# A change to a kernel

A Trainium2 kernel in raw Bass. Each change is traced through the code before it is run; then its result is given, and at the end why.

## The inputs

The reference program's inputs, by name, type and shape:

~~~text
x: float32 [8, 1024, 128]
adj: float32 [8, 1024, 1024]
L0_gnn_w_se: float32 [3, 128]
L0_gnn_b_se: float32 [3]
L0_gnn_conv1_w: float32 [128, 128, 1]
L0_gnn_bn1_g: float32 [128]
L0_gnn_bn1_b: float32 [128]
L0_gnn_bn1_m: float32 [128]
L0_gnn_bn1_v: float32 [128]
L0_gnn_conv2_w: float32 [128, 128, 17]
L0_gnn_bn2_g: float32 [128]
L0_gnn_bn2_b: float32 [128]
L0_gnn_bn2_m: float32 [128]
L0_gnn_bn2_v: float32 [128]
L0_gnn_w_msg: float32 [128, 128]
L0_gnn_b_msg: float32 [128]
L0_gnn_w_ih: float32 [384, 256]
L0_gnn_b_ih: float32 [384]
L0_gnn_w_hh: float32 [384, 128]
L0_gnn_b_hh: float32 [384]
~~~

## The kernel

This version passes the check below. Parts that the changes do not touch are left out, as marked.

~~~python
from contextlib import ExitStack
import concourse.bass as bass
from concourse import mybir
F32 = mybir.dt.float32
F32R = mybir.dt.float32r
ALU = mybir.AluOpType
ACT = mybir.ActivationFunctionType
AX = mybir.AxisListType
P = 128
TAPS = 17
PAD = TAPS // 2
GROUPS = -(-TAPS // 3)
FULL = TAPS // 3
EPS = 1e-5
KROWS = 16
ROFF = 32
SOFF = 4
BANK = 512
W_C1 = 0
W_MSG = W_C1 + P
W_SE = W_MSG + P
W_HH = W_SE + SOFF
W_IHC = W_HH + 3 * P
W_IHN = W_IHC + 3 * P
W_C2 = W_IHN + 3 * P
W_RAW = W_C2 + TAPS * P
W_U = [W_C2 + k * GROUPS * P for k in range(4)]
W_ALL = W_U[3] + FULL * P
(G1, B1, M1, V1, G2, B2, M2, V2, BI_R, BI_Z, BI_N, BH_R, BH_Z, BH_N) = range(14)
(SC1, SH1, SC2, SH2, HB_R, HB_Z, HB_N) = range(7)
def build(nc, xT, adjT, w_c1, w_msg, w_se, w_hh, w_ih, w_c2, vec, b_msg, b_se, out):
    B, D, N = xT.shape
    NC = N // P
    HALVES = N // BANK
    SLOTS = 4
    LPB = NC // SLOTS
    T = N // 2
    DW = (N + 2 * PAD - 2) // 2
    with ExitStack() as ctx:
        def sb(name, shape, dt=F32):
            return ctx.enter_context(nc.sbuf_tensor(name, shape, dt))
        def pb(name, shape):
            return ctx.enter_context(nc.psum_tensor(name, shape, F32))
        def sem(name):
            return ctx.enter_context(nc.semaphore(name))
        w_hi = sb("w_hi", [P, W_ALL], F32R)
        w_lo = sb("w_lo", [P, W_ALL], F32R)
        vecs = sb("vecs", [P, 14])
# ... lines 49 to 51 left out
        ident = sb("ident", [P, P])
# ... lines 53 to 73 left out
        n_hi = sb("n_hi", [P, N], F32R)
        n_lo = sb("n_lo", [P, N], F32R)
# ... lines 76 to 81 left out
        gates = sb("gates", [P, N + max(2 * N, W_RAW)])
        w_f = gates[:, N:N + W_RAW]
        g_r = gates[:, 0:N]
        g_z = gates[:, N:2 * N]
        g_n = gates[:, 2 * N:3 * N]
# ... lines 87 to 89 left out
        u2 = x_gate[:, 0:GROUPS * P]
        stats = sb("stats", [P, NC, 6])
# ... lines 92 to 94 left out
        rstd = sb("rstd", [P, NC])
        shift = sb("shift", [P, NC])
        ps_s = pb("ps_s", [P, N])
        ps_n = pb("ps_n", [P, N])
        ps_c = pb("ps_c", [P, N])
        ps_m = pb("ps_m", [P, N])
        CPB = BANK // (P + SOFF)
        def by_node_out(c, a, z):
            ps, c = (ps_m, c) if c < 2 * CPB else (ps_s, c - 2 * CPB)
            at = c // CPB * BANK + c % CPB * (P + SOFF)
            return ps[:, at + a:at + z]
        def by_node_in_m(a, z):
            banks = ps_m[:].rearrange("p (h n) -> p h n", h=2)[:, :, 0:CPB * (P + SOFF)]
# ... lines 108 to 110 left out
            return rest.rearrange("p (c n) -> p c n", n=P + SOFF)[:, :, a:z]
        w_first_in = sem("w_first_in"); w_conv_in = sem("w_conv_in"); w_gates_in = sem("w_gates_in"); v_in = sem("v_in"); x_in = sem("x_in"); xg_in = sem("xg_in")
        adj_in = [sem(f"adj_in{q}") for q in range(SLOTS)]
        y_out_free = sem("y_out_free")
        ident_zero = sem("ident_zero"); ident_set = sem("ident_set")
        w_hi_set = sem("w_hi_set"); w_lo_set = sem("w_lo_set"); w_step = sem("w_step"); se_zero = sem("se_zero")
        consts_set = sem("consts_set"); bn_eps = sem("bn_eps"); bn_rstd = sem("bn_rstd")
        dv_step = sem("dv_step"); dv_set = sem("dv_set"); pads_set = sem("pads_set")
        scores_ready = sem("scores_ready"); nmp_done = sem("nmp_done"); m1_ready = sem("m1_ready"); m2_ready = sem("m2_ready")
        m0_ready = sem("m0_ready"); m3_ready = sem("m3_ready")
        r_ready = sem("r_ready"); z_ready = sem("z_ready"); hn_ready = sem("hn_ready")
        in_ready = sem("in_ready"); conv1_ready = sem("conv1_ready"); by_node_ready = sem("by_node_ready")
        aug_ready = sem("aug_ready"); yT_ready = sem("yT_ready")
# ... lines 124 to 128 left out
        n_act = sem("n_act")
# ... lines 130 to 133 left out
        rn_set = sem("rn_set"); pre_n_set = sem("pre_n_set")
        p_set = sem("p_set"); q_set = sem("q_set"); y_set = sem("y_set"); stats_set = sem("stats_set")
# ... lines 136 to 140 left out
        def runs(eng, batch):
            batch(0, 0, True, False)
            with eng.Fori(0, (B - 2) // 2) as i:
                batch(i * 2 + 1, 1, False, False)
                batch(i * 2 + 2, 0, False, False)
            batch(B - 1, (B - 1) % 2, False, True)
        @block.sync
        def _(sp):
            def load_x(b, p):
                sp.dma_start(x_f[p][:], xT[b]).then_inc(x_in, 16)
# ... lines 151 to 196 left out
        def _(pe):
            def three(outs, w0, w1, rhs_hi, rhs_lo, first, last):
                w_h, w_l = w_hi[:, w0:w1], w_lo[:, w0:w1]
                for lhs, rhs, k in ((w_h, rhs_hi, 0), (w_h, rhs_lo, 1), (w_l, rhs_hi, 2)):
                    for o, r in zip(outs, rhs):
                        mm = pe.matmul(o, lhs, r, start=(first and k == 0), stop=(last and k == 2))
                return mm
            def banks(t, off=0):
                return [t[:, off + h * BANK:off + (h + 1) * BANK] for h in range(HALVES)]
            def scores(b, c):
                if c == 0:
                    pe.wait_ge(operands_set, 2 * (b + 1))
                else:
                    pe.wait_ge(exp_done, b * NC + c)
                for o, r in zip(banks(ps_s), banks(score_r)):
                    mm = pe.matmul(o, score_l[:, c * P:(c + 1) * P], r, start=True, stop=True)
                mm.then_inc(scores_ready, 1)
            def sum_messages(b, p, c, first):
                if c == 0:
                    pe.wait_ge(msg_lo_set, b + 1)
                    if not first:
                        pe.wait_ge(n_lo_set, b)
                pe.wait_ge(a_lo_set, b * NC + c + 1)
                m_h, m_l = (t[p][:, c * P:(c + 1) * P] for t in (msg_hi, msg_lo))
                a_h, a_l = banks(a_hi[c % 2]), banks(a_lo[c % 2])
                for lhs, rhs, k in ((m_h, a_h, 0), (m_h, a_l, 1), (m_l, a_h, 2)):
                    for o, r in zip(banks(ps_n), rhs):
                        mm = pe.matmul(o, lhs, r, start=(c == 0 and k == 0), stop=(c == NC - 1 and k == 2))
                mm.then_inc(nmp_done, 1)
            M2, M1, M3, M0 = (2, 2, 0, GROUPS), (1, 1, 0, GROUPS), (3, 0, 1, FULL), (0, 0, 0, GROUPS)
            conv_passes = [(m, d, at + 3 * g, g, s, g == 0 and s == 0, g == n - 1 and s == 2)
                           for m, d, at, n in (M2, M1, M3, M0) for g in range(n) for s in range(3)]
            conv_until = (12, 13, 15, 22, 36, 42, 56, len(conv_passes))
            bank_of = {1: 0, 2: 1, 0: 0, 3: 1}
            weights_of = {2: 2, 1: 3, 3: 4, 0: 5}
            def conv2(b, n0, n1, first):
                for n in range(n0, n1):
                    m, d, i, g, s, begins, ends = conv_passes[n]
                    if begins:
                        if first:
                            pe.wait_ge(w_lo_set, weights_of[m])
                        if m != 0:
                            pe.wait_ge(d_lo_set[d], b + 1)
                        if m == 2 and not first:
                            pe.wait_ge(c_sum_set[1], b)
                        if m == 1 and not first:
                            pe.wait_ge(c_sum_set[0], b)
                        if m == 3:
                            pe.wait_ge(m2_set, b + 1)
                        if m == 0:
                            pe.wait_ge(ab_set, b + 1)
                    w = (w_lo if s == 2 else w_hi)[:, W_U[m] + g * P:W_U[m] + (g + 1) * P]
                    h = (d_lo if s == 1 else d_hi)[d][:, i % 2, i // 2:i // 2 + T]
                    mm = pe.matmul(ps_c[:, bank_of[m] * T:(bank_of[m] + 1) * T], w, h, start=begins, stop=ends)
                    if ends:
                        mm.then_inc((m0_ready, m1_ready, m2_ready, m3_ready)[m], 1)
            def conv1(n, p, ps):
                pe.wait_ge(x_lo_set, n + 1)
                three(banks(ps), W_C1, W_C1 + P, banks(x_hi[p]), banks(x_lo[p]),
                      True, True).then_inc(conv1_ready, 1)
            def by_node(n, p, left_s):
                for c in range(NC):
# ... lines 259 to 265 left out
            def score_operands(n):
                pe.wait_ge(aug_set, n + 1)
                for c in range(NC):
                    mm = pe.transpose(ps_s[:, c * P:(c + 1) * P], s_aug[:, c, :], ident[:])
                mm.then_inc(aug_ready, 1)
            def gate_hn(g, p):
                for h in range(2):
                    pe.wait_ge(normed[h], g + 1)
                three(banks(ps_m), W_HH + 2 * P, W_HH + 3 * P, banks(x_hi[p]), banks(x_lo[p]),
                      True, True).then_inc(hn_ready, 1)
            def gate_rz(g, p, j, ready):
# ... lines 277 to 285 left out
                three(banks(ps_m), W_IHC + j * P, W_IHC + (j + 1) * P, banks(c_hi), banks(c_lo),
                      False, True).then_inc(ready, 1)
            def gate_r(g, p):
                pe.wait_ge(hn_act, g + 1)
                gate_rz(g, p, 0, r_ready)
            def gate_z(g, p):
                pe.wait_ge(r_act, g + 1)
                gate_rz(g, p, 1, z_ready)
            def gate_in(g):
                pe.wait_ge(z_act, g + 1)
                three(banks(ps_m), W_IHC + 2 * P, W_IHC + 3 * P, banks(c_hi), banks(c_lo), True, False)
                three(banks(ps_m), W_IHN + 2 * P, W_IHN + 3 * P, banks(n_hi), banks(n_lo),
                      False, True).then_inc(in_ready, 1)
            def turn_y(g):
                pe.wait_ge(y_set, g + 1)
                for c in range(NC):
                    mm = pe.transpose(ps_m[:, c * P:(c + 1) * P], g_n[:, c * P:(c + 1) * P], ident[:])
                mm.then_inc(yT_ready, 1)
            def batch(b, p, first, last):
                for c in range(NC):
                    n0, n1 = conv_until[c - 1] if c else 0, conv_until[c]
                    mid = (n0 + n1) // 2
                    if c == 6 and not last:
                        pe.wait_ge(ps_s_left, b + 2)
                    scores(b, c)
                    if c in (1, 2, 3, 5):
                        mid = n0 if c == 5 else n1
                    conv2(b, n0, mid, first)
                    if not first:
                        if c == 0:
                            sum_messages(b - 1, 1 - p, NC - 1, False)
                            gate_hn(b - 1, 1 - p)
                        if c == 1:
                            gate_r(b - 1, 1 - p)
                        if c == 2:
# ... lines 321 to 323 left out
                    if c == 4 and not last:
                        if not first:
                            pe.wait_ge(pre_n_set, b)
                        conv1(b + 1, 1 - p, ps_m)
                    if c == 5 and not last:
# ... lines 329 to 335 left out
                        pe.wait_ge(exp_done, (b + 1) * NC)
                        score_operands(b + 1)
                    conv2(b, mid, n1, first)
                    if c > 0:
                        sum_messages(b, p, c - 1, first)
                if first:
                    pe.wait_ge(w_lo_set, 6)
            pe.wait_ge(ident_set, 1)
            pe.wait_ge(w_lo_set, 1)
            pe.wait_ge(x_lo_set, 1)
            by_node(0, 0, None)
            conv1(0, 0, ps_c)
            pe.wait_ge(ps_s_left, 1)
            score_operands(0)
            pe.wait_ge(h_f_set, 1)
            pe.wait_ge(msg_f_set, 1)
            runs(pe, batch)
            g, p = B - 1, (B - 1) % 2
            x_h, x_l = banks(x_hi[p]), banks(x_lo[p])
            c_h, c_l = banks(c_hi), banks(c_lo)
            pe.wait_ge(exp_done, B * NC)
            three(banks(ps_s), W_HH, W_HH + P, x_h, x_l, True, False)
            gate_hn(g, p)
            sum_messages(g, p, NC - 1, False)
            pe.wait_ge(c_sum_set[0], B)
            pe.wait_ge(c_sum_set[1], B)
            three(banks(ps_c), W_HH + P, W_HH + 2 * P, x_h, x_l, True, False)
            pe.wait_ge(c_lo_set[0], B)
            pe.wait_ge(c_lo_set[1], B)
            three(banks(ps_s), W_IHC, W_IHC + P, c_h, c_l, False, False)
            three(banks(ps_c), W_IHC + P, W_IHC + 2 * P, c_h, c_l, False, False)
            pe.wait_ge(hn_act, B)
            three(banks(ps_m), W_IHC + 2 * P, W_IHC + 3 * P, c_h, c_l, True, False)
            pe.wait_ge(n_lo_set, B)
            for ps, j, ready in ((ps_s, 0, r_ready), (ps_m, 2, in_ready), (ps_c, 1, z_ready)):
                three(banks(ps), W_IHN + j * P, W_IHN + (j + 1) * P, banks(n_hi), banks(n_lo),
                      False, True).then_inc(ready, 1)
            pe.wait_ge(pre_n_set, B)
            turn_y(g)
        @block.scalar
        def _(act):
            def exps(b, c, first):
                if not (first and c < 2):
                    act.wait_ge(a_lo_set, b * NC + c - 1)
                act.wait_ge(scores_ready, b * NC + c + 1)
                act.activation(a_f[c % 2][:], ps_s[:], ACT.Exp, scale=-1.0).then_inc(exp_done, 1)
            def a_high(b, c, first):
                if not (first and c < 2):
                    act.wait_ge(nmp_done, b * NC + c - 1)
                act.wait_ge(masked, b * NC + c + 1)
                act.copy(a_hi[c % 2][:], a_f[c % 2][:]).then_inc(a_hi_set, 1)
            def x_high(n, p, reused):
                act.wait_ge(x_in, 16 * (n + 1))
                if reused:
                    act.wait_ge(z_ready, n - 1)
                act.copy(x_hi[p][:], x_f[p][:]).then_inc(x_hi_set, 1)
            def h_full(n, prev, ps):
                act.wait_ge(conv1_ready, n + 1)
                if prev:
                    act.wait_ge(d_lo_set[0], n)
                act.activation(h_f[:, PAD:PAD + N], ps[:], ACT.Relu, bias=dv[:, SH1:SH1 + 1],
                               scale=dv[:, SC1:SC1 + 1]).then_inc(h_f_set, 1)
            def d_high(n, d, prev):
                act.wait_ge(d_f_set[d], n + 1)
                if prev:
                    act.wait_ge((m0_ready, m1_ready, m2_ready)[d], n)
                act.copy(d_hi[d][:], d_f[:]).then_inc(d_hi_set[d], 1)
# ... lines 403 to 406 left out
            def msg_high(n, p, reused):
                act.wait_ge(msg_f_set, n + 1)
                if reused:
                    act.wait_ge(nmp_done, (n - 1) * NC)
                act.activation(msg_hi[p][:], msg_f, ACT.Relu).then_inc(msg_hi_set, 1)
            def both_operands(n):
                act.wait_ge(aug_ready, n + 1)
                act.copy(score_l[:], ps_s[0:KROWS, :]).then_inc(operands_set, 1)
                act.copy(score_r[:], ps_s[ROFF:ROFF + KROWS, :]).then_inc(operands_set, 1)
            def c_high(n, odd, prev):
                act.wait_ge(c_sum_set[odd], n + 1)
                if not odd:
                    act.wait_ge(c_lo_set[1], n + 1)
                elif prev:
                    act.wait_ge(c_lo_set[0], n)
                    act.wait_ge(in_ready, n)
                act.activation(c_f[:], ab[:, odd, :], ACT.Relu, bias=dv[:, SH2:SH2 + 1]).then_inc(c_f_set, 1)
                act.activation(c_hi[:, odd::2], ab[:, odd, :], ACT.Relu,
                               bias=dv[:, SH2:SH2 + 1]).then_inc(c_hi_set, 1)
            def n_high(n, prev):
                act.wait_ge(nmp_done, (n + 1) * NC)
                if prev:
                    act.wait_ge(in_ready, n)
                act.copy(n_hi[:], ps_n[:]).then_inc(n_hi_set, 1)
            def act_hn(g):
                act.wait_ge(hn_ready, g + 1)
                act.activation(g_n, ps_m[:], ACT.Identity, bias=dv[:, HB_N:HB_N + 1],
                               scale=0.5).then_inc(hn_act, 1)
            def act_r(g, ps):
                act.wait_ge(r_ready, g + 1)
                act.activation(g_r, ps[:], ACT.Tanh, bias=dv[:, HB_R:HB_R + 1],
                               scale=0.5).then_inc(r_act, 1)
            def act_z(g, ps):
                act.wait_ge(z_ready, g + 1)
                act.wait_ge(y_out_free, 16 + 32 * g)
                act.activation(g_z, ps[:], ACT.Tanh, bias=dv[:, HB_Z:HB_Z + 1],
                               scale=0.5).then_inc(z_act, 1)
            def act_n(g):
                act.wait_ge(pre_n_set, g + 1)
                act.activation(g_r, g_r, ACT.Tanh, bias=vecs[:, BI_N:BI_N + 1]).then_inc(n_act, 1)
            def norm_apply(g):
                act.wait_ge(shift_set, g + 1)
                for c in range(NC // 2, NC):
                    ins = act.activation(y_out[:, c, :], ps_m[:, c * P:(c + 1) * P], ACT.Identity,
                                         bias=shift[:, c:c + 1], scale=rstd[:, c:c + 1])
                ins.then_inc(normed[1], 1)
            def batch(b, p, first, last):
                for c in range(NC):
# ... lines 455 to 461 left out
                        msg_high(b + 1, 1 - p, not first)
                    if c == 7 and not last:
                        both_operands(b + 1)
                    a_high(b, c, first)
                    if c == 0 and not first:
                        c_high(b - 1, 0, True)
                    if c == 1:
                        d_high(b, 1, not first)
                        if not first:
                            act_r(b - 1, ps_m)
                    if c == 2:
                        if not first:
                            act_z(b - 1, ps_m)
                        if not last:
                            x_high(b + 1, 1 - p, not first)
                    if c == 3:
                        d_high(b, 0, not first)
                        copy_m2(b)
                    if c == 4 and not last:
                        h_full(b + 1, True, ps_m)
                    if c == 5 and not last:
                        d_high(b + 1, 2, True)
                    if c == 7:
                        if not first:
                            norm_apply(b - 1)
                        c_high(b, 1, not first)
            x_high(0, 0, False)
            msg_high(0, 0, False)
            act.wait_ge(dv_set, 1)
            h_full(0, False, ps_c)
            both_operands(0)
            d_high(0, 2, False)
            runs(act, batch)
            c_high(B - 1, 0, True)
            act_hn(B - 1)
            n_high(B - 1, True)
            act_r(B - 1, ps_s)
            act_z(B - 1, ps_c)
            act_n(B - 1)
            norm_apply(B - 1)
        @block.vector
        def _(dve):
            def mask(b, c):
                dve.wait_ge(exp_done, b * NC + c + 1)
                dve.wait_ge(adj_in[c % SLOTS], 16 * (b * LPB + c // SLOTS + 1))
                dve.tensor_tensor(a_f[c % 2][:], a_f[c % 2][:], adj_ring[:, c % SLOTS, :],
                                  ALU.mult).then_inc(masked, 1)
            def a_low(b, c):
                dve.wait_ge(a_hi_set, b * NC + c + 1)
                dve.tensor_tensor(a_lo[c % 2][:], a_f[c % 2][:], a_hi[c % 2][:].bitcast(F32),
                                  ALU.subtract).then_inc(a_lo_set, 1)
            def messages_and_s(n, prev, gates_before):
                if prev:
                    dve.wait_ge(aug_set, n)
                if gates_before:
                    dve.wait_ge(q_set, n - 1)
                dve.wait_ge(by_node_ready, n + 1)
                m = 2 * CPB
                msg = msg_f.rearrange("p (c d) -> p c d", c=NC)
                dve.tensor_tensor(msg[:, m:, :], by_node_in_s(0, P),
                                  bmsg[:].unsqueeze(1).to_broadcast([P, NC - m, P]), ALU.add)
                dve.tensor_tensor(s_f[:, m:, :], by_node_in_s(P, P + SOFF),
                                  bse[:].unsqueeze(1).to_broadcast([P, NC - m, SOFF]),
                                  ALU.add).then_inc(ps_s_left, 1)
                dve.tensor_tensor(s_f[:, 0:m, :].rearrange("p (h c) k -> p h c k", h=2),
                                  by_node_in_m(P, P + SOFF),
                                  bse[:].unsqueeze(1).unsqueeze(1).to_broadcast([P, 2, CPB, SOFF]),
                                  ALU.add).then_inc(s_f_set, 1)
                dve.tensor_tensor(msg[:, 0:m, :].rearrange("p (h c) d -> p h c d", h=2), by_node_in_m(0, P),
                                  bmsg[:].unsqueeze(1).unsqueeze(1).to_broadcast([P, 2, CPB, P]),
                                  ALU.add).then_inc(msg_f_set, 1)
            def msg_low(n, p):
                dve.wait_ge(msg_hi_set, n + 1)
                dve.scalar_tensor_tensor(out=msg_lo[p][:], in0=msg_f, scalar=0.0,
                                         in1=msg_hi[p][:].bitcast(F32), op0=ALU.max,
                                         op1=ALU.subtract).then_inc(msg_lo_set, 1)
            STEPS = 10
            def score_rows(n):
                def rows(a, z, right=False):
                    o = ROFF if right else 0
                    return s_aug[:, :, o + a:o + z]
                def done(ins, k):
                    ins.then_inc(s_step, 1)
                    return n * STEPS + k
                dve.wait_ge(s_f_set, n + 1)
                done(dve.tensor_tensor(s_sq[:], s_f[:], s_f[:], ALU.mult), 1)
                at_hi = done(dve.tensor_copy(rows(0, 3).bitcast(F32R), s_f[:, :, 0:3]), 2)
                dve.wait_ge(s_step, at_hi)
                at_norm = done(dve.tensor_reduce(s_norm[:], s_sq[:, :, 0:3], AX.X, ALU.add), 3)
                at_lo = done(dve.tensor_tensor(rows(3, 6).bitcast(F32R), s_f[:, :, 0:3], rows(0, 3),
                                               ALU.subtract), 4)
                dve.wait_ge(s_step, at_norm)
                at_qhi = done(dve.tensor_copy(rows(12, 13).bitcast(F32R), s_norm[:]), 5)
                dve.wait_ge(s_step, at_lo)
                done(dve.tensor_copy(rows(6, 12), rows(0, 6)), 6)
                dve.wait_ge(s_step, at_qhi)
                at_qlo = done(dve.tensor_tensor(rows(13, 14).bitcast(F32R), s_norm[:], rows(12, 13),
                                                ALU.subtract), 7)
                done(dve.tensor_scalar(rows(0, 6, True), rows(0, 6), -2.0, None, ALU.mult), 8)
                done(dve.tensor_scalar(rows(6, 9, True), rows(3, 6), -2.0, None, ALU.mult), 9)
                done(dve.tensor_scalar(rows(9, 12, True), rows(0, 3), -2.0, None, ALU.mult), 10)
                dve.wait_ge(s_step, at_qlo)
                dve.tensor_copy(rows(14, 16, True), rows(12, 14)).then_inc(aug_set, 1)
            def add_m1(n):
                dve.wait_ge(m1_ready, n + 1)
                dve.wait_ge(x_m2_set, n + 1)
                dve.scalar_tensor_tensor(out=ab[:], in0=ps_c[:, 0:T].unsqueeze(1).to_broadcast([P, 2, T]),
                                         scalar=dv[:, SC2:SC2 + 1], in1=ab[:],
                                         op0=ALU.mult, op1=ALU.add).then_inc(ab_set, 1)
            def add_m0_or_m3(n, odd):
                dve.wait_ge((m0_ready, m3_ready)[odd], n + 1)
                dve.wait_ge(ab_set, n + 1)
                dve.scalar_tensor_tensor(out=ab[:, odd, :], in0=ps_c[:, odd * T:(odd + 1) * T],
                                         scalar=dv[:, SC2:SC2 + 1], in1=ab[:, odd, :],
                                         op0=ALU.mult, op1=ALU.add).then_inc(c_sum_set[odd], 1)
            def c_even_low(n):
                dve.wait_ge(c_hi_set, 2 * (n + 1))
                dve.tensor_tensor(c_lo[:, 0::2], c_f[:], c_hi[:, 0::2].bitcast(F32),
                                  ALU.subtract).then_inc(c_lo_set[0], 1)
            def n_low(n):
                dve.wait_ge(n_hi_set, n + 1)
                dve.tensor_tensor(n_lo[:], ps_n[:], n_hi[:].bitcast(F32), ALU.subtract).then_inc(n_lo_set, 1)
            def reset_n(g):
                dve.wait_ge(r_act, g + 1)
                dve.scalar_tensor_tensor(out=g_n, in0=g_r, scalar=1.0, in1=g_n, op0=ALU.add,
                                         op1=ALU.mult).then_inc(rn_set, 1)
            def pre_n(g):
                dve.wait_ge(in_ready, g + 1)
                dve.wait_ge(rn_set, g + 1)
                dve.tensor_tensor(g_r, ps_m[:], g_n, ALU.add).then_inc(pre_n_set, 1)
            def blend_x(g):
                dve.wait_ge(z_act, g + 1)
                dve.wait_ge(pre_n_set, g + 1)
                dve.wait_ge(xg_in, 16 * (g + 1))
                dve.scalar_tensor_tensor(out=g_n, in0=g_z, scalar=3.0, in1=x_gate[:], op0=ALU.add,
                                         op1=ALU.mult).then_inc(p_set, 1)
            def blend_n(g):
                dve.wait_ge(n_act, g + 1)
                dve.wait_ge(p_set, g + 1)
                dve.scalar_tensor_tensor(out=g_z, in0=g_z, scalar=-1.0, in1=g_r, op0=ALU.add,
                                         op1=ALU.mult).then_inc(q_set, 1)
            NORM_STEPS = 6
            def norm_stats(g):
                dve.wait_ge(yT_ready, g + 1)
                for c in range(NC):
                    ins = dve.bn_stats(stats[:, c, :], ps_m[:, c * P:(c + 1) * P])
                ins.then_inc(stats_set, 1)
                me, qe, mo, qo = (stats[:, :, k] for k in (1, 2, 4, 5))
                half = P // 2
                dve.wait_ge(stats_set, g + 1)
                dve.tensor_tensor(norm_d[:], me, mo, ALU.subtract).then_inc(norm_step, 1)
                dve.tensor_tensor(norm_m[:], me, mo, ALU.add).then_inc(norm_step, 1)
                dve.tensor_tensor(norm_q[:], qe, qo, ALU.add).then_inc(norm_step, 1)
                dve.wait_ge(norm_step, NORM_STEPS * g + 2)
                dve.tensor_tensor(norm_d[:], norm_d[:], norm_d[:], ALU.mult).then_inc(norm_step, 1)
                dve.tensor_scalar(norm_m[:], norm_m[:], -0.5, None, ALU.mult).then_inc(norm_step, 1)
                dve.wait_ge(norm_step, NORM_STEPS * g + 4)
                dve.scalar_tensor_tensor(out=norm_q[:], in0=norm_d[:], scalar=half / 2, in1=norm_q[:],
                                         op0=ALU.mult, op1=ALU.add).then_inc(norm_step, 1)
                dve.wait_ge(norm_step, NORM_STEPS * g + 6)
                dve.tensor_scalar(rstd[:], norm_q[:], 1.0 / P, 4 * EPS, ALU.mult, ALU.add).then_inc(var_set, 1)
            def norm_apply(g):
                dve.wait_ge(shift_set, g + 1)
                for c in range(NC // 2):
                    ins = dve.tensor_scalar(y_out[:, c, :], ps_m[:, c * P:(c + 1) * P],
                                            rstd[:, c:c + 1], shift[:, c:c + 1], ALU.mult, ALU.add)
                ins.then_inc(normed[0], 1)
            def batch(b, p, first, last):
                for c in range(NC):
                    mask(b, c)
                    if c == 0 and not first:
                        add_m0_or_m3(b - 1, 0)
                        n_low(b - 1)
                    if c == 2 and not first:
                        reset_n(b - 1)
                    if c == 6 and not last:
                        msg_low(b + 1, 1 - p)
                    if c == 7:
                        add_m0_or_m3(b, 1)
                    a_low(b, c)
                    if c == 0 and not first:
                        c_even_low(b - 1)
                    if first and c == 0:
                        split_u(1, u1, 3)
                    if first and c == 1:
                        split_g2(4)
                    if first and c == 2:
                        split_g0(5)
                    if first and c == 3:
                        dve.wait_ge(w_gates_in, 16 * 3)
                        split_weights(W_HH, W_C2, 6)
                    if c == 3 and not first:
                        pre_n(b - 1)
                        blend_x(b - 1)
                    if c == 4:
                        if not first:
                            blend_n(b - 1)
                        add_m1(b)
                    if c == 5 and not last:
                        messages_and_s(b + 1, True, not first)
                        score_rows(b + 1)
                    if c == 6 and not first:
                        norm_stats(b - 1)
                    if c == 7 and not first:
                        norm_apply(b - 1)
            dve.memset(h_f[:, 0:PAD], 0.0)
            dve.memset(h_f[:, PAD + N:], 0.0).then_inc(pads_set, 1)
            dve.memset(s_aug[:], 0.0).then_inc(se_zero, 1)
            dve.wait_ge(se_zero, 1)
            dve.memset(s_aug[:, :, 14:16], 1.0)
            dve.memset(s_aug[:, :, ROFF + 12:ROFF + 14], 1.0)
            dve.memset(bse[:, 3:4], 0.0)
            dve.memset(w_f[:, W_SE + 3:W_SE + 4], 0.0).then_inc(se_zero, 1)
            dve.memset(norm_d[:], 0.0).then_inc(normed[0], 1)
            dve.memset(norm_m[:], 0.0).then_inc(normed[1], 1)
            dve.memset(norm_q[:], 0.0).then_inc(y_out_free, 16)
            def split_weights(w0, w1, k):
                dve.tensor_copy(w_hi[:, w0:w1], w_f[:, w0:w1]).then_inc(w_hi_set, 1)
                dve.wait_ge(w_hi_set, k)
                dve.tensor_tensor(w_lo[:, w0:w1], w_f[:, w0:w1], w_hi[:, w0:w1].bitcast(F32),
                                  ALU.subtract).then_inc(w_lo_set, 1)
            def taps(k, n):
                return w_f[:, W_C2 + k * P:].rearrange("p (g n) -> p g n", n=P)[:, 0:3 * n - 2:3, :]
            def used(w, m, n):
                return w[:, W_U[m]:W_U[m] + n * P].rearrange("p (g n) -> p g n", n=P)
            def sum_taps():
                v1, v2 = (u.rearrange("p (g n) -> p g n", n=P) for u in (u1, u2))
                dve.wait_ge(w_conv_in, 16)
                dve.tensor_tensor(v1[:, 0:FULL, :], taps(0, FULL), taps(2, FULL), ALU.add).then_inc(w_step, 1)
                dve.tensor_copy(v1[:, FULL:, :], taps(0, GROUPS)[:, FULL:, :]).then_inc(w_step, 1)
                dve.wait_ge(w_step, 2)
                dve.tensor_tensor(v2, v1, taps(1, GROUPS), ALU.subtract).then_inc(w_step, 1)
                dve.wait_ge(w_step, 3)
                dve.tensor_tensor(v1, v1, taps(1, GROUPS), ALU.add).then_inc(w_step, 1)
                dve.wait_ge(w_step, 4)
            def split_scaled(hi, lo, src, scale, k):
                dve.tensor_scalar(hi, src, scale, None, ALU.mult).then_inc(w_hi_set, 1)
                dve.wait_ge(w_hi_set, k)
                dve.scalar_tensor_tensor(out=lo, in0=src, scalar=scale, in1=hi.bitcast(F32),
                                         op0=ALU.mult, op1=ALU.subtract).then_inc(w_lo_set, 1)
            def split_u(m, u, k):
                at = slice(W_U[m], W_U[m] + GROUPS * P)
                split_scaled(w_hi[:, at], w_lo[:, at], u, 0.5, k)
            def split_g2(k):
                split_scaled(used(w_hi, 3, FULL), used(w_lo, 3, FULL), taps(2, FULL), -1.0, k)
            def split_g0(k):
                split_scaled(used(w_hi, 0, GROUPS), used(w_lo, 0, GROUPS), taps(0, GROUPS), 1.0, k)
            dve.wait_ge(se_zero, 2)
            dve.wait_ge(w_first_in, 16 * 3)
            split_weights(W_C1, W_SE + SOFF, 1)
            dve.wait_ge(x_hi_set, 1)
            dve.tensor_tensor(x_lo[0][:], x_f[0][:], x_hi[0][:].bitcast(F32), ALU.subtract).then_inc(x_lo_set, 1)
            dve.wait_ge(v_in, 16 * 3)
            dve.tensor_scalar(bn_var[:], vecs[:, V1:V2 + 1:V2 - V1], EPS, None, ALU.add).then_inc(bn_eps, 1)
            dve.wait_ge(bn_rstd, 1)
            for k, (g, b, m, sc, sh) in enumerate(((G1, B1, M1, SC1, SH1), (G2, B2, M2, SC2, SH2))):
                dve.tensor_tensor(dv[:, sc:sc + 1], vecs[:, g:g + 1], bn_var[:, k:k + 1],
                                  ALU.mult).then_inc(dv_step, 1)
                dve.wait_ge(dv_step, 2 * k + 1)
                dve.tensor_tensor(bn_var[:, k:k + 1], vecs[:, m:m + 1], dv[:, sc:sc + 1],
                                  ALU.mult).then_inc(dv_step, 1)
                dve.wait_ge(dv_step, 2 * k + 2)
                dve.tensor_tensor(dv[:, sh:sh + 1], vecs[:, b:b + 1], bn_var[:, k:k + 1], ALU.subtract)
            dve.tensor_tensor(dv[:, HB_R:HB_Z + 1], vecs[:, BI_R:BI_Z + 1], vecs[:, BH_R:BH_Z + 1],
                              ALU.add).then_inc(dv_step, 1)
            dve.wait_ge(dv_step, 5)
            dve.tensor_scalar(dv[:, HB_R:HB_Z + 1], dv[:, HB_R:HB_Z + 1], 0.5, None, ALU.mult)
            dve.tensor_scalar(dv[:, HB_N:HB_N + 1], vecs[:, BH_N:BH_N + 1], 0.5, None,
                              ALU.mult).then_inc(dv_set, 1)
            messages_and_s(0, False, False)
            score_rows(0)
            msg_low(0, 0)
            sum_taps()
            split_u(2, u2, 2)
            runs(dve, batch)
            add_m0_or_m3(B - 1, 0)
            c_even_low(B - 1)
            n_low(B - 1)
            reset_n(B - 1)
            pre_n(B - 1)
            blend_x(B - 1)
            blend_n(B - 1)
            dve.wait_ge(q_set, B)
            dve.tensor_tensor(g_n, g_n, g_z, ALU.subtract).then_inc(y_set, 1)
            norm_stats(B - 1)
            norm_apply(B - 1)
        @block.gpsimd
        def _(pool):
            pool.memset(neg_half[:], -0.5).then_inc(consts_set, 1)
            pool.memset(ident[:], 0.0).then_inc(ident_zero, 1)
            pool.wait_ge(ident_zero, 1)
            pool.affine_select(out=ident[:], in_=ident[:], compare_op=ALU.not_equal, fill=1.0, base=0,
                               pattern=[[-1, P]], channel_multiplier=1).then_inc(ident_set, 1)
            pool.wait_ge(consts_set, 1)
            pool.wait_ge(bn_eps, 1)
            pool.tensor_tensor(bn_var[:], bn_var[:], neg_half[:, 0:2], ALU.pow).then_inc(bn_rstd, 1)
            def norm_scale(g):
                pool.wait_ge(var_set, g + 1)
                pool.tensor_tensor(rstd[:], rstd[:], neg_half[:], ALU.pow).then_inc(rstd_set, 1)
                pool.wait_ge(rstd_set, g + 1)
                pool.tensor_tensor(shift[:], norm_m[:], rstd[:], ALU.mult).then_inc(shift_set, 1)
            def x_low(n, p):
                pool.wait_ge(x_hi_set, n + 1)
                pool.tensor_tensor(x_lo[p][:], x_f[p][:], x_hi[p][:].bitcast(F32),
                                   ALU.subtract).then_inc(x_lo_set, 1)
            def differences(n, d):
                pool.wait_ge({2: h_f_set, 1: d_lo_set[2], 0: d_lo_set[1]}[d], n + 1)
                a, z, op = ((0, 2, ALU.subtract), (1, 2, ALU.add), (2, 1, ALU.subtract))[d]
                at = [h_f[:, k:k + 2 * DW].rearrange("p (t q) -> p q t", q=2) for k in (a, z)]
                pool.tensor_tensor(d_f[:], at[0], at[1], op).then_inc(d_f_set[d], 1)
            def d_low(n, d):
                pool.wait_ge(d_hi_set[d], n + 1)
                pool.tensor_tensor(d_lo[d][:], d_f[:], d_hi[d][:].bitcast(F32),
                                   ALU.subtract).then_inc(d_lo_set[d], 1)
            def c_odd_low(n):
                pool.wait_ge(c_hi_set, 2 * n + 1)
                pool.tensor_tensor(c_lo[:, 1::2], c_f[:], c_hi[:, 1::2].bitcast(F32),
                                   ALU.subtract).then_inc(c_lo_set[1], 1)
            def add_x(n, p):
                pool.wait_ge(m2_set, n + 1)
                x = x_f[p][:].rearrange("p (t q) -> p q t", q=2)
                pool.tensor_tensor(ab[:, 0, :], x[:, 0, :], m2_f[:], ALU.add)
                pool.tensor_tensor(ab[:, 1, :], x[:, 1, :], m2_f[:], ALU.subtract).then_inc(x_m2_set, 1)
            def blend(g):
                pool.wait_ge(q_set, g + 1)
                pool.tensor_tensor(g_n, g_n, g_z, ALU.subtract).then_inc(y_set, 1)
            def batch(b, p, first, last):
                differences(b, 1)
                d_low(b, 1)
                differences(b, 0)
                if not last:
                    x_low(b + 1, 1 - p)
                d_low(b, 0)
                add_x(b, p)
                if not last:
                    differences(b + 1, 2)
                if not first:
                    blend(b - 1)
                if not last:
                    d_low(b + 1, 2)
                if not first:
                    norm_scale(b - 1)
                c_odd_low(b)
            pool.wait_ge(pads_set, 1)
            differences(0, 2)
            d_low(0, 2)
            runs(pool, batch)
            norm_scale(B - 1)
_ORDER = ["xT", "adjT", "w_c1", "w_msg", "w_se", "w_hh", "w_ih", "w_c2", "vec", "b_msg", "b_se"]
def kernel(**inputs):
# ... lines 812 to 833 left out
    args = [nc.dram_tensor(f"{n}_in", arrays[n].shape, F32, kind="ExternalInput").ap() for n in _ORDER]
    out = nc.dram_tensor("out", a["x"].shape, F32, kind="ExternalOutput").ap()
# ... lines 836 to 839 left out
~~~

## The check

Each version is built for the chip and then run in the instruction-level simulator with its race detector on. The run must end, and the outputs must be finite and agree with the reference within bounds. A version can fail by a data race, a semaphore race, a deadlock, NaN or inf, wrong values, a read of memory that it has not written, or a refusal by the build. The simulator fills memory that was never written with NaN and refuses most reads of bytes that still belong to an earlier tile. The race detector takes semaphore waits and drains, with what follows from them, as order. Queue order serves between TensorE's matmuls and transposes, except in the row-tile case below; on another engine it does not order a compute instruction's write after an earlier compute instruction's read, whatever the distance. It also counts as data races, when nothing orders them, two engines on one PSUM bank and 32-partition quadrant, reads included; two matmuls from different row tiles of one tiling mode into one bank and quadrant; and two Pool instructions in which different Q7 cores both read or both write the same 16 partitions, the cores being counted from each operand's start partition. A wait on an engine's compute instruction covers its earlier compute instructions. Most reads of SBUF or PSUM bytes last written under another tensor's name are refused, padding included.

## Change 1, to the kernel above

~~~diff
--- before.py
+++ after.py
@@ -16,6 +16,7 @@
 ROFF = 32
 SOFF = 4
 BANK = 512
+WARM_UP = 40
 W_C1 = 0
 W_MSG = W_C1 + P
 W_SE = W_MSG + P
@@ -98,6 +99,10 @@
         ps_n = pb("ps_n", [P, N])
         ps_c = pb("ps_c", [P, N])
         ps_m = pb("ps_m", [P, N])
+        def taps(k, n):
+            return w_f[:, W_C2 + k * P:].rearrange("p (g n) -> p g n", n=P)[:, 0:3 * n - 2:3, :]
+        def used(w, m, n):
+            return w[:, W_U[m]:W_U[m] + n * P].rearrange("p (g n) -> p g n", n=P)
         CPB = BANK // (P + SOFF)
         def by_node_out(c, a, z):
             ps, c = (ps_m, c) if c < 2 * CPB else (ps_s, c - 2 * CPB)
@@ -114,6 +119,8 @@
         y_out_free = sem("y_out_free")
         ident_zero = sem("ident_zero"); ident_set = sem("ident_set")
         w_hi_set = sem("w_hi_set"); w_lo_set = sem("w_lo_set"); w_step = sem("w_step"); se_zero = sem("se_zero")
+        w_gates_hi_set = sem("w_gates_hi_set"); w_gates_lo_set = sem("w_gates_lo_set")
+        w_g0_hi_set = sem("w_g0_hi_set"); w_g0_lo_set = sem("w_g0_lo_set")
         consts_set = sem("consts_set"); bn_eps = sem("bn_eps"); bn_rstd = sem("bn_rstd")
         dv_step = sem("dv_step"); dv_set = sem("dv_set"); pads_set = sem("pads_set")
         scores_ready = sem("scores_ready"); nmp_done = sem("nmp_done"); m1_ready = sem("m1_ready"); m2_ready = sem("m2_ready")
@@ -228,13 +235,13 @@
                            for m, d, at, n in (M2, M1, M3, M0) for g in range(n) for s in range(3)]
             conv_until = (12, 13, 15, 22, 36, 42, 56, len(conv_passes))
             bank_of = {1: 0, 2: 1, 0: 0, 3: 1}
-            weights_of = {2: 2, 1: 3, 3: 4, 0: 5}
+            weights_of = {2: (w_lo_set, 2), 1: (w_lo_set, 3), 3: (w_lo_set, 4), 0: (w_g0_lo_set, 1)}
             def conv2(b, n0, n1, first):
                 for n in range(n0, n1):
                     m, d, i, g, s, begins, ends = conv_passes[n]
                     if begins:
                         if first:
-                            pe.wait_ge(w_lo_set, weights_of[m])
+                            pe.wait_ge(*weights_of[m])
                         if m != 0:
                             pe.wait_ge(d_lo_set[d], b + 1)
                         if m == 2 and not first:
@@ -307,10 +314,13 @@
                     mid = (n0 + n1) // 2
                     if c == 6 and not last:
                         pe.wait_ge(ps_s_left, b + 2)
-                    scores(b, c)
                     if c in (1, 2, 3, 5):
                         mid = n0 if c == 5 else n1
+                    if not (first and c == 0):
+                        scores(b, c)
                     conv2(b, n0, mid, first)
+                    if first and c == 0:
+                        scores(b, c)
                     if not first:
                         if c == 0:
                             sum_messages(b - 1, 1 - p, NC - 1, False)
@@ -339,12 +349,14 @@
                     if c > 0:
                         sum_messages(b, p, c - 1, first)
                 if first:
-                    pe.wait_ge(w_lo_set, 6)
+                    pe.wait_ge(w_gates_lo_set, 1)
             pe.wait_ge(ident_set, 1)
+            for _ in range(WARM_UP):
+                pe.transpose(ps_n[:, 0:P], ident[:], ident[:])
             pe.wait_ge(w_lo_set, 1)
             pe.wait_ge(x_lo_set, 1)
+            conv1(0, 0, ps_c)
             by_node(0, 0, None)
-            conv1(0, 0, ps_c)
             pe.wait_ge(ps_s_left, 1)
             score_operands(0)
             pe.wait_ge(h_f_set, 1)
@@ -353,25 +365,30 @@
             g, p = B - 1, (B - 1) % 2
             x_h, x_l = banks(x_hi[p]), banks(x_lo[p])
             c_h, c_l = banks(c_hi), banks(c_lo)
+            n_h, n_l = banks(n_hi), banks(n_lo)
             pe.wait_ge(exp_done, B * NC)
             three(banks(ps_s), W_HH, W_HH + P, x_h, x_l, True, False)
-            gate_hn(g, p)
             sum_messages(g, p, NC - 1, False)
             pe.wait_ge(c_sum_set[0], B)
             pe.wait_ge(c_sum_set[1], B)
             three(banks(ps_c), W_HH + P, W_HH + 2 * P, x_h, x_l, True, False)
+            pe.wait_ge(n_lo_set, B)
+            three(banks(ps_s), W_IHN, W_IHN + P, n_h, n_l, False, False)
+            three(banks(ps_c), W_IHN + P, W_IHN + 2 * P, n_h, n_l, False, False)
+            three(banks(ps_n), W_IHN + 2 * P, W_IHN + 3 * P, n_h, n_l, True, False)
             pe.wait_ge(c_lo_set[0], B)
             pe.wait_ge(c_lo_set[1], B)
-            three(banks(ps_s), W_IHC, W_IHC + P, c_h, c_l, False, False)
-            three(banks(ps_c), W_IHC + P, W_IHC + 2 * P, c_h, c_l, False, False)
-            pe.wait_ge(hn_act, B)
-            three(banks(ps_m), W_IHC + 2 * P, W_IHC + 3 * P, c_h, c_l, True, False)
-            pe.wait_ge(n_lo_set, B)
-            for ps, j, ready in ((ps_s, 0, r_ready), (ps_m, 2, in_ready), (ps_c, 1, z_ready)):
-                three(banks(ps), W_IHN + j * P, W_IHN + (j + 1) * P, banks(n_hi), banks(n_lo),
-                      False, True).then_inc(ready, 1)
-            pe.wait_ge(pre_n_set, B)
-            turn_y(g)
+            three(banks(ps_s), W_IHC, W_IHC + P, c_h, c_l, False, True).then_inc(r_ready, 1)
+            gate_hn(g, p)
+            three(banks(ps_c), W_IHC + P, W_IHC + 2 * P, c_h, c_l, False, True).then_inc(z_ready, 1)
+            for h in range(2):
+                three(banks(ps_n)[h:h + 1], W_IHC + 2 * P, W_IHC + 3 * P, c_h[h:h + 1], c_l[h:h + 1],
+                      False, True).then_inc(in_ready, 1)
+            for h in range(2):
+                pe.wait_ge(y_set, B + h)
+                for c in range(h * NC // 2, (h + 1) * NC // 2):
+                    mm = pe.transpose(ps_m[:, c * P:(c + 1) * P], g_n[:, c * P:(c + 1) * P], ident[:])
+                mm.then_inc(yT_ready, 1)
         @block.scalar
         def _(act):
             def exps(b, c, first):
@@ -465,10 +482,14 @@
                     a_high(b, c, first)
                     if c == 0 and not first:
                         c_high(b - 1, 0, True)
+                    if c == 0 and first:
+                        act.wait_ge(w_gates_in, 16 * 3)
+                        act.copy(w_hi[:, W_HH:W_C2], w_f[:, W_HH:W_C2]).then_inc(w_gates_hi_set, 1)
+                        act.copy(used(w_hi, 0, GROUPS), taps(0, GROUPS)).then_inc(w_g0_hi_set, 1)
                     if c == 1:
-                        d_high(b, 1, not first)
                         if not first:
                             act_r(b - 1, ps_m)
+                        d_high(b, 1, not first)
                     if c == 2:
                         if not first:
                             act_z(b - 1, ps_m)
@@ -481,23 +502,30 @@
                         h_full(b + 1, True, ps_m)
                     if c == 5 and not last:
                         d_high(b + 1, 2, True)
-                    if c == 7:
+                    if c == 7 and not last:
                         if not first:
                             norm_apply(b - 1)
                         c_high(b, 1, not first)
             x_high(0, 0, False)
-            msg_high(0, 0, False)
             act.wait_ge(dv_set, 1)
             h_full(0, False, ps_c)
+            d_high(0, 2, False)
+            msg_high(0, 0, False)
             both_operands(0)
-            d_high(0, 2, False)
             runs(act, batch)
+            n_high(B - 1, True)
+            c_high(B - 1, 1, True)
             c_high(B - 1, 0, True)
+            norm_apply(B - 2)
+            act_r(B - 1, ps_s)
             act_hn(B - 1)
-            n_high(B - 1, True)
-            act_r(B - 1, ps_s)
             act_z(B - 1, ps_c)
-            act_n(B - 1)
+            for h in range(2):
+                half = slice(h * N // 2, (h + 1) * N // 2)
+                act.wait_ge(pre_n_set, B + h)
+                act.activation(g_r[:, half], g_r[:, half], ACT.Tanh,
+                               bias=vecs[:, BI_N:BI_N + 1]).then_inc(n_act, 1)
+            act.wait_ge(shift_set, B)
             norm_apply(B - 1)
         @block.vector
         def _(dve):
@@ -601,10 +629,11 @@
                 dve.scalar_tensor_tensor(out=g_z, in0=g_z, scalar=-1.0, in1=g_r, op0=ALU.add,
                                          op1=ALU.mult).then_inc(q_set, 1)
             NORM_STEPS = 6
-            def norm_stats(g):
-                dve.wait_ge(yT_ready, g + 1)
-                for c in range(NC):
-                    ins = dve.bn_stats(stats[:, c, :], ps_m[:, c * P:(c + 1) * P])
+            def norm_stats(g, halves=1):
+                for h in range(halves):
+                    dve.wait_ge(yT_ready, g + 1 + h)
+                    for c in range(h * NC // halves, (h + 1) * NC // halves):
+                        ins = dve.bn_stats(stats[:, c, :], ps_m[:, c * P:(c + 1) * P])
                 ins.then_inc(stats_set, 1)
                 me, qe, mo, qo = (stats[:, :, k] for k in (1, 2, 4, 5))
                 half = P // 2
@@ -636,20 +665,17 @@
                         reset_n(b - 1)
                     if c == 6 and not last:
                         msg_low(b + 1, 1 - p)
-                    if c == 7:
+                    if c == 7 and not last:
                         add_m0_or_m3(b, 1)
+                    if c == 5 and not last:
+                        messages_and_s(b + 1, True, not first)
                     a_low(b, c)
                     if c == 0 and not first:
                         c_even_low(b - 1)
                     if first and c == 0:
                         split_u(1, u1, 3)
-                    if first and c == 1:
+                    if first and c == 2:
                         split_g2(4)
-                    if first and c == 2:
-                        split_g0(5)
-                    if first and c == 3:
-                        dve.wait_ge(w_gates_in, 16 * 3)
-                        split_weights(W_HH, W_C2, 6)
                     if c == 3 and not first:
                         pre_n(b - 1)
                         blend_x(b - 1)
@@ -658,11 +684,10 @@
                             blend_n(b - 1)
                         add_m1(b)
                     if c == 5 and not last:
-                        messages_and_s(b + 1, True, not first)
                         score_rows(b + 1)
-                    if c == 6 and not first:
+                    if c == 6 and not first and not last:
                         norm_stats(b - 1)
-                    if c == 7 and not first:
+                    if c == 7 and not first and not last:
                         norm_apply(b - 1)
             dve.memset(h_f[:, 0:PAD], 0.0)
             dve.memset(h_f[:, PAD + N:], 0.0).then_inc(pads_set, 1)
@@ -680,10 +705,6 @@
                 dve.wait_ge(w_hi_set, k)
                 dve.tensor_tensor(w_lo[:, w0:w1], w_f[:, w0:w1], w_hi[:, w0:w1].bitcast(F32),
                                   ALU.subtract).then_inc(w_lo_set, 1)
-            def taps(k, n):
-                return w_f[:, W_C2 + k * P:].rearrange("p (g n) -> p g n", n=P)[:, 0:3 * n - 2:3, :]
-            def used(w, m, n):
-                return w[:, W_U[m]:W_U[m] + n * P].rearrange("p (g n) -> p g n", n=P)
             def sum_taps():
                 v1, v2 = (u.rearrange("p (g n) -> p g n", n=P) for u in (u1, u2))
                 dve.wait_ge(w_conv_in, 16)
@@ -704,8 +725,6 @@
                 split_scaled(w_hi[:, at], w_lo[:, at], u, 0.5, k)
             def split_g2(k):
                 split_scaled(used(w_hi, 3, FULL), used(w_lo, 3, FULL), taps(2, FULL), -1.0, k)
-            def split_g0(k):
-                split_scaled(used(w_hi, 0, GROUPS), used(w_lo, 0, GROUPS), taps(0, GROUPS), 1.0, k)
             dve.wait_ge(se_zero, 2)
             dve.wait_ge(w_first_in, 16 * 3)
             split_weights(W_C1, W_SE + SOFF, 1)
@@ -728,22 +747,36 @@
             dve.tensor_scalar(dv[:, HB_R:HB_Z + 1], dv[:, HB_R:HB_Z + 1], 0.5, None, ALU.mult)
             dve.tensor_scalar(dv[:, HB_N:HB_N + 1], vecs[:, BH_N:BH_N + 1], 0.5, None,
                               ALU.mult).then_inc(dv_set, 1)
+            sum_taps()
+            split_u(2, u2, 2)
             messages_and_s(0, False, False)
             score_rows(0)
             msg_low(0, 0)
-            sum_taps()
-            split_u(2, u2, 2)
             runs(dve, batch)
+            add_m0_or_m3(B - 1, 1)
             add_m0_or_m3(B - 1, 0)
+            n_low(B - 1)
+            norm_stats(B - 2)
             c_even_low(B - 1)
-            n_low(B - 1)
+            norm_apply(B - 2)
             reset_n(B - 1)
-            pre_n(B - 1)
+            halves = [slice(h * N // 2, (h + 1) * N // 2) for h in range(2)]
+            dve.wait_ge(rn_set, B)
+            for h in range(2):
+                dve.wait_ge(in_ready, B + h)
+                dve.tensor_tensor(g_r[:, halves[h]], ps_n[:, halves[h]], g_n[:, halves[h]],
+                                  ALU.add).then_inc(pre_n_set, 1)
+            dve.wait_ge(pre_n_set, B + 1)
             blend_x(B - 1)
-            blend_n(B - 1)
-            dve.wait_ge(q_set, B)
-            dve.tensor_tensor(g_n, g_n, g_z, ALU.subtract).then_inc(y_set, 1)
-            norm_stats(B - 1)
+            for h in range(2):
+                dve.wait_ge(n_act, B + h)
+                dve.wait_ge(p_set, B)
+                dve.scalar_tensor_tensor(out=g_z[:, halves[h]], in0=g_z[:, halves[h]], scalar=-1.0,
+                                         in1=g_r[:, halves[h]], op0=ALU.add, op1=ALU.mult).then_inc(q_set, 1)
+                dve.wait_ge(q_set, B + h)
+                dve.tensor_tensor(g_n[:, halves[h]], g_n[:, halves[h]], g_z[:, halves[h]],
+                                  ALU.subtract).then_inc(y_set, 1)
+            norm_stats(B - 1, 2)
             norm_apply(B - 1)
         @block.gpsimd
         def _(pool):
@@ -787,7 +820,15 @@
                 pool.tensor_tensor(g_n, g_n, g_z, ALU.subtract).then_inc(y_set, 1)
             def batch(b, p, first, last):
                 differences(b, 1)
+                if first:
+                    pool.wait_ge(w_gates_hi_set, 1)
+                    pool.tensor_tensor(w_lo[:, W_HH:W_C2], w_f[:, W_HH:W_C2],
+                                       w_hi[:, W_HH:W_C2].bitcast(F32), ALU.subtract).then_inc(w_gates_lo_set, 1)
                 d_low(b, 1)
+                if first:
+                    pool.wait_ge(w_g0_hi_set, 1)
+                    pool.tensor_tensor(used(w_lo, 0, GROUPS), taps(0, GROUPS),
+                                       used(w_hi, 0, GROUPS).bitcast(F32), ALU.subtract).then_inc(w_g0_lo_set, 1)
                 differences(b, 0)
                 if not last:
                     x_low(b + 1, 1 - p)
@@ -799,9 +840,11 @@
                     blend(b - 1)
                 if not last:
                     d_low(b + 1, 2)
-                if not first:
+                if not first and not last:
                     norm_scale(b - 1)
                 c_odd_low(b)
+                if last:
+                    norm_scale(b - 1)
             pool.wait_ge(pads_set, 1)
             differences(0, 2)
             d_low(0, 2)
~~~

### Trace

1. The diff, in order.
- `WARM_UP = 40`; `taps` and `used` move to the top.
- Four semaphores are new: `w_gates_hi_set`, `w_gates_lo_set`, `w_g0_hi_set`, `w_g0_lo_set`. M0 weights now wait on `w_g0_lo_set`.
- PE: in the first batch at c=0, conv2 comes before scores; the first batch ends on `w_gates_lo_set`; 40 transposes go into `ps_n[:, 0:P]`; conv1 precedes by_node.
- PE tail: new matmul order, `ps_n` takes the `in` gate, `wait_ge(hn_act, B)` and `wait_ge(pre_n_set, B)` go, and transposes run in halves.
- ACT: gate and tap-0 weight copies at c=0; `act_r` before `d_high(b, 1)`; setup and tail reordered.
- DVE: `messages_and_s` before `a_low` at c=5; weight splits removed; sum_taps earlier; last batch's `add_m3`, `norm_stats` and `norm_apply` move to a tail in halves.
- Pool: low halves of the moved weights; in the last batch `norm_scale` goes after `c_odd_low`.

2. Warm-up. Does anything else touch `ps_n` bank 0 then? Its next user is `sum_messages(0,0)` with `start=(c == 0 and k == 0)`, on the same PE queue and with 128 rows as before. `ident` is covered by `ident_set` 1. No reader looks at `ps_n` before `nmp_done` 8. Nothing is wrong here.

3. Moved weights. ACT waits `w_gates_in` 48, but `taps(0, GROUPS)` reads the conv weights, which `w_conv_in` guards. Is that load ordered? `a_high(0,0)` has waited `masked` 1. DVE's `mask(0,0)` follows `sum_taps`, which waits `w_conv_in` 16. The load is therefore ordered before the copy. Pool waits each hi semaphore before its subtract. PE waits `w_g0_lo_set` 1 at M0 and `w_gates_lo_set` 1 before batch 1, so the gate buffers over `w_f` are not written sooner by way of PE. All these operands are in SBUF, which Pool may use.

4. Startup cycle? PE: conv1(0) needs x_lo, then by_node, `ps_s_left` 1, score_operands, `h_f_set` 1, `msg_f_set` 1. DVE reaches `messages_and_s(0)` after `split_u(2)`, which needs only its own w_hi count 2. ACT: `h_full` needs conv1_ready 1 and dv_set; `d_high(0,2)` needs Pool's `d_f_set[2]`; Pool needs h_f_set. PE's first conv2 trip, n 0 to 5, waits w_lo_set 2 and d_lo_set[2] 1. Pool waits at `w_gates_hi_set` after differences(0,1); ACT issues that copy at c=0 before its `d_high(0,1)` at c=1. There is no cycle.

5. c=5 on DVE: `messages_and_s(b+1)` waits by_node_ready b+2 before `a_low(b,5)`. The PE lines issuing by_node are left out; `sum_messages(b, p, 4)` after them needs only a_lo of chunk 4, already issued. The printed lines show no cycle.

6. Middle batch, ACT: `act_r(b-1)` now precedes `d_high(b,1)`. PE's `gate_r` has `pe.wait_ge(hn_act, g + 1)`, so r_ready, and with it r_act, implies that act_hn finished. This matters for `reset_n`, whose only wait is `r_act`.

7. Tail counts. The batches leave in_ready, yT_ready, y_set, pre_n_set, q_set and n_act at B-1. The tail adds two to each: waits are B and B+1. `norm_stats(B-1, 2)` waits yT_ready B, then B+1, matching. The halves of `ps_n` and `ps_m` are 512 columns, one bank each, so DVE reads bank 0 while PE writes bank 1 without collision.

8. Does the tail lock before it reaches the gates? DVE: add_m3, add_m0 (c_sum_set to B), n_low needs n_hi_set B, and ACT's first tail step gives that from nmp_done B*8. PE's last sum_messages needs a_lo_set B*8, already done. norm_stats(B-2) gives var_set. Pool's c_odd_low waits c_hi_set 2B-1 from ACT's odd c_high, then norm_scale(B-2) serves ACT's and DVE's norm_apply(B-2). c_even_low waits 2B from the even c_high, which follows c_lo_set[1] B. Everything moves on. `n_low` and `n_high` are ordered on ps_n, and PE overwrites ps_n only after n_lo_set B.

9. Is `g_n` ordered in the tail? PE now issues `three(banks(ps_s), W_IHC, ..., False, True).then_inc(r_ready, 1)` and only then `gate_hn(g, p)`. ACT runs `act_r(B - 1, ps_s)` and then `act_hn(B - 1)`. The latter writes `g_n` from ps_m after `hn_ready` B. DVE's `reset_n(B - 1)` is:
`dve.wait_ge(r_act, g + 1)`, then `out=g_n, in0=g_r, ..., in1=g_n`.
r_act B is met by act_r, issued before act_hn, so it covers nothing about act_hn. Before the change act_hn came ahead of act_r on ACT, and "a wait on an engine's compute instruction covers its earlier compute instructions" gave the order.

10. Could another wait close it? DVE waits before reset_n are c_hi_set 2B, c_lo, shift_set B-1 and the like; all their sources precede act_hn. hn_act is waited on only inside `gate_r` (up to B-1) now that the tail's `pe.wait_ge(hn_act, B)` is removed, and PE's later r_ready no longer depends on it. The following `dve.wait_ge(rn_set, B)` waits on DVE's own reset_n. in_ready B comes afterwards and does not order act_hn either. Nothing orders ACT's write of `gates[:, 2N:3N]` against DVE's read and write.

11. Timing: gate_hn needs normed[0] B from DVE's norm_apply(B-2), immediately before reset_n, and then six full-bank matmuls plus an activation on ACT. reset_n can therefore start while g_n still holds the previous batch's y. The stale values are finite, so wrong results would accompany the race, but the detector reports the unordered access itself.

12. Other late places: `g_r` halves pass by pre_n_set and n_act; `blend_x` waits pre_n_set B+1 before overwriting g_n; `rstd` is rewritten after n_act, which follows ACT's norm_apply(B-2). They close. The unordered g_n pair exists on every schedule and no earlier fault was found, so the forecast is a data race at the last batch's `reset_n` against `act_hn`.

Verdict before the run: it fails with a data race (chance of passing: 4 in 100).

### Result

The version failed with a data race.

~~~text
RaceCondition: Single-core race (core 0)
WRITE(gates) without proper synchronization with prior op WRITE(gates) which is DVE instruction #491, but this WRITE is only synchronized with DVE instructions through #490.
Prior Instruction I-2543 : DVE TensorScalarPtr wait:S[r_act]>=8 out=[dt.float32@gates_set+2048:[[4612, 128], [1, 1024]]] in=[dt.float32@gates_set:[[4612, 128], [1, 1024]], 1, dt.float32@gates_set+2048:[[4612, 128], [1, 1024]]] op0=AluOpType.add reverse0=False op1=AluOpType.mult reverse1=False apply_transpose=False is_tensor_scalar_addr=False is_scalar_tensor_tensor=True is_tensor_tensor_scan=False negate_second_output=False  update:S[rn_set]++1
Current Instruction I-1933 : ACT Activation wait:S[hn_ready]>=8 out=[dt.float32@gates_set+2048:[[4612, 128], [1, 1024]]] in=[dt.float32@ps_m_set:[[1024, 128], [1, 1024]], dt.float32@dv_set+6:[[7, 128], [1, 1]], 0.5, 0] func=ActivationFunctionType.Identity  update:S[hn_act]++1
~~~

## Trying a fix

Steps 9 and 10 found it. Prior I-2543 is DVE's `reset_n`, waiting `r_act>=8`; current I-1933 is ACT's `act_hn`, synchronized only through DVE #490, not #491. Both write `gates+2048`. DVE must wait for `hn_act` B; delaying `reset_n` keeps the new PE order.

~~~diff
--- before.py
+++ after.py
@@ -760,4 +760,5 @@
             c_even_low(B - 1)
             norm_apply(B - 2)
+            dve.wait_ge(hn_act, B)
             reset_n(B - 1)
             halves = [slice(h * N // 2, (h + 1) * N // 2) for h in range(2)]
~~~

The wait orders `act_hn` before `reset_n`, and through `y_set` also before the transposes into `ps_m`. `hn_act` reaches B exactly once per gate pass. No cycle arises: `gate_hn` needs `normed` B, and DVE's share comes from `norm_apply(B - 2)`, already issued ahead of the wait. The counts of the later halves are unchanged. A second fault in the tail, hidden so far, is the main risk, but the traced waits look complete. Chance of passing: 91 in 100.

The patched version passed the check.

The pass confirms that the wait on `hn_act` orders the pair without a deadlock, and that the forecast's hidden tail fault does not show in the check; the patched version was not run on a chip. The patch cures the fault. It gives up only the freedom of `reset_n(B - 1)` to start before `act_hn` ends, which the product needs anyway, and keeps the new PE and ACT order. The try's phrase that `hn_act` reaches B once per gate pass is wrong: each gate pass raises it by one, and the last pass brings it to B. In the printed tail, issuing `act_hn(B - 1)` before `act_r(B - 1, ps_s)` again would be another way to order the pair; it was not run.

## Why change 1 failed

The deciding rule comes from the check's statement: a wait on an engine's compute instruction covers the awaited instruction and the earlier compute instructions on its engine, never a later one. Before the change these things, among others, protected `g_n`: ACT ran `act_hn` before `act_r`, and PE's `pe.wait_ge(hn_act, B)` stood before the matmuls that raise `r_ready`. By the Trainium skill's architecture overview, engines run independently and meet only through semaphores, so a chip can overwrite the product or consume stale `g_n`. Neither version was run on a chip.

The trace in hindsight. Steps 9 and 10 decided it: the swapped ACT order, then the search for another closing wait. Step 10 has one false item: the "DVE waits before reset_n are c_hi_set 2B, c_lo". No printed DVE line waits on `c_lo_set`; DVE only increments `c_lo_set[0]`, and `c_even_low` waits on `c_hi_set`. The finding does not depend on it.

The failing run settles that the `g_n` pair is unordered and that the simulator ran `reset_n` first. The pass of the patched version leaves no second failure in the check from the startup, the weight split or the tail halves. Step 5 rested partly on left-out `batch` lines, while step 6 rested on the printed `pe.wait_ge(hn_act, g + 1)` of `gate_r`.

To carry over. When two producers on one engine are swapped, check every consumer that waits only for the one formerly issued later: that wait no longer covers the other producer's write through the engine's order, so some other chain of waits has to order it.
